# A change to a kernel

A Trainium2 kernel in Tile. Each change is traced through the code before it is run; then its result is given, and at the end why.

## The kernel

This version passes the check below. Parts that the changes do not touch are left out, as marked.

~~~python
from contextlib import ExitStack
import concourse.bass as bass
import concourse.tile as tile
from concourse import mybir
from concourse._compat import with_exitstack
from concourse.masks import make_identity
F32 = mybir.dt.float32
I32 = mybir.dt.int32
AF = mybir.ActivationFunctionType
ALU = mybir.AluOpType
AX = mybir.AxisListType
PSUM = bass.MemoryType.PSUM
DRAM = bass.MemoryType.DRAM
P = 128
H = W = 64
HW = H * W
HP = WP = H + 2
TAPS = 9
CH = 512
NCH = HW // CH
NE = 4
TOPK = 2
GN_EPS = 1e-5
BN_EPS = 1e-5
REACH = 2.0
SW = 8
NS = W // SW
NB = HW // NS // P
# ... lines 29 to 45 left out
NQ = HP * WP // P
TQ = 4
MARGIN = WP + 1
@with_exitstack
def deform_moe_conv(
# ... lines 51 to 62 left out
    expert_w: bass.AP,
    expert_b: bass.AP,
    shared_w: bass.AP,
# ... lines 66 to 70 left out
):
    nc = tc.nc
    B = x.shape[0]
    const = ctx.enter_context(tc.tile_pool(name="const", bufs=1))
    small = ctx.enter_context(tc.tile_pool(name="small", bufs=2))
    ydram = ctx.enter_context(tc.tile_pool(name="ydram", bufs=1, space=DRAM))
    gsel = const.tile([P, 32, 4], F32, name="gsel")
# ... lines 78 to 85 left out
    )
    gsel = gsel.rearrange("p a b -> p (a b)")
    nhalf = const.tile([P, 1], F32, name="nhalf")
    nc.gpsimd.memset(nhalf, -0.5)
    ident = const.tile([P, P], F32, name="ident")
    make_identity(nc, ident)
    db_sb = const.tile([P, 1], F32, name="db_sb")
    gamma_sb = const.tile([P, 1], F32, name="gamma_sb")
    beta_sb = const.tile([P, 1], F32, name="beta_sb")
    offb_sb = const.tile([P, 1], F32, name="offb_sb")
    lower = const.tile([P, NE, NE], F32, name="lower")
    nc.gpsimd.memset(lower, 1.0)
    nc.gpsimd.affine_select(
        out=lower, in_=lower, compare_op=ALU.is_gt, fill=0.0, base=0,
        pattern=[[1, NE], [-1, NE]], channel_multiplier=0,
    )
    gw_sb = const.tile([P, NE], F32, name="gw_sb")
    gb_sb = const.tile([P, NE], F32, name="gb_sb")
# ... lines 104 to 123 stand in the diff
        nc.vector.tensor_tensor(d, mv[:, 0:1], pm[:, 0:1], ALU.subtract)
        e = small.tile([P, 1], F32, name="e")
        nc.vector.scalar_tensor_tensor(e, d, d, mv[:, 1:2], ALU.mult, ALU.add)
        yield
        pv = ps.tile([P, CH], F32, name="pv", tag=tag)
        nc.tensor.matmul(pv[:, 0:1], lhsT=gsel, rhs=e, start=True, stop=True)
        gm = small.tile([P, 1], F32, name="gm")
        nc.vector.tensor_tensor(gm, mv[:, 0:1], d, ALU.subtract)
        scale = small.tile([P, 1], F32, name="scale")
        rsqrt(scale, pv[:, 0:1], GN_EPS)
        yield
        shift = small.tile([P, 1], F32, name="shift")
        nc.vector.scalar_tensor_tensor(shift, gm, -1.0, scale, ALU.mult, ALU.mult)
        pooled = small.tile([P, 1], F32, name="pooled")
        nc.vector.tensor_tensor(pooled, d, scale, ALU.mult)
        made.extend((scale, shift, pooled, gm))
    def idle(n):
        for _ in range(n):
            yield
    def padded(pool, name):
        t = pool.tile([P, HP, WP], F32, name=name)
        nc.vector.memset(t[:, 0, :], 0.0)
        nc.vector.memset(t[:, HP - 1, :], 0.0)
        nc.vector.memset(t[:, 1 : HP - 1, 0:1], 0.0)
        nc.vector.memset(t[:, 1 : HP - 1, WP - 1 : WP], 0.0)
        return t
    def by_windows():
        with ExitStack() as st:
            a1 = st.enter_context(tc.tile_pool(name="a1", bufs=1))
            a2 = st.enter_context(tc.tile_pool(name="a2", bufs=2))
            a3 = st.enter_context(tc.tile_pool(name="a3", bufs=3))
            a4 = st.enter_context(tc.tile_pool(name="a4", bufs=2))
            a5 = st.enter_context(tc.tile_pool(name="a5", bufs=2))
            a6 = st.enter_context(tc.tile_pool(name="a6", bufs=1))
            dram = st.enter_context(tc.tile_pool(name="dram", bufs=1, space=DRAM))
            ps_a = st.enter_context(tc.tile_pool(name="ps_a", bufs=2, space=PSUM))
            ps_o = st.enter_context(tc.tile_pool(name="ps_o", bufs=1, space=PSUM))
            ps_v = st.enter_context(tc.tile_pool(name="ps_v", bufs=3, space=PSUM))
            ps_y = st.enter_context(tc.tile_pool(name="ps_y", bufs=1, space=PSUM))
            st.enter_context(tc.manual_schedule())
            offw_sb = a6.tile([P, TAPS, 32], F32, name="offw_sb")
            dw_sb = a6.tile([P, TAPS, P], F32, name="dw_sb")
            base = a6.tile([P, 32], F32, name="base")
            grid = a6.tile([P, HAT], F32, name="grid")
            xs = a1.tile([P, HP, W], F32, name="xs")
            part = lambda c: xs[:, 1 + 8 * c : 9 + 8 * c, :].rearrange("p h w -> p (h w)")
            warm = const.tile([P, 1], F32, name="warm")
            nc.scalar.activation(warm, nhalf, AF.Sigmoid)
            for c in range(NCH):
# ... lines 173 to 207 left out
            def load(b, engine, n):
                for c in range(0, NCH, n):
                    engine.dma_start(
                        out=xs[:, 1 + 8 * c : 1 + 8 * (c + n), :].rearrange("p h w -> p (h w)"),
                        in_=x[b, :, c * CH : (c + n) * CH],
                    )
                    yield
            def positions(b, h):
                if h == 0:
                    made[b] = (
                        a2.tile([P, 2, NB, 4, 32], F32, name="om"),
                        a2.tile([P, NS, TAPS, NB], F32, name="msk"),
                    )
                return made[b]
            def transform(h, vt, *engines):
                e1, e2, e0, e3 = engines
                n = W // 4
                c0 = W // 2 * h
                even = lambda a, m: xs[:, :, c0 + a : c0 + a + 2 * m - 1 : 2]
                odd = lambda a, m: xs[:, :, c0 + a + 1 : c0 + a + 2 * m : 2]
                e1.tensor_tensor(vt[:, 1], even(0, n), odd(0, n), ALU.add)
                e2.tensor_tensor(vt[:, 2], odd(0, n), even(0, n), ALU.subtract)
                yield
                if h == 0:
                    e0.tensor_tensor(
                        vt[:, 0, :, 1:], odd(0, n - 1), odd(2, n - 1), ALU.subtract
                    )
                    e0.tensor_scalar(vt[:, 0, :, 0:1], odd(0, 1), -1.0, None, ALU.mult)
                    e3.tensor_tensor(vt[:, 3], even(0, n), even(2, n), ALU.subtract)
                else:
                    e0.tensor_tensor(vt[:, 0], odd(-2, n), odd(0, n), ALU.subtract)
                    e3.tensor_tensor(
                        vt[:, 3, :, : n - 1], even(0, n - 1), even(2, n - 1), ALU.subtract
                    )
                    e0.tensor_copy(vt[:, 3, :, n - 1 : n], even(2 * n - 2, 1))
# ... lines 243 to 256 left out
            def offsets(pc):
                half = a1.tile([P, H, SW // 2], F32, name="ohalf")
# ... lines 259 to 271 left out
            def turn(oc):
                po = ps_a.tile([P, NB, 4, 32], F32, name="po", tag="aux")
# ... lines 274 to 279 left out
            def reaches(b, h, flat):
                nc.vector.tensor_reduce(
                    reach[:, 2 * b + h : 2 * b + h + 1], flat[:, :, 0:18], AX.XY, ALU.max,
                    apply_absolute_value=True,
                )
            def place(b, h, flat):
                nc.vector.tensor_tensor(
                    made[b][0][:, h].rearrange("p a b c -> p (a b) c"), flat,
                    base.unsqueeze(1).to_broadcast([P, 4 * NB, 32]), ALU.add,
                )
            def mask(b, h):
                om, msk = made[b]
# ... lines 292 to 295 left out
            def table(b, engine, ps, tag):
                v = tables[b % 2].rearrange("(x r) (y c) -> r x y c", r=2, c=P)
                pairs = HP // 2
                for j0 in range(0, pairs, 4):
                    n = min(4, pairs - j0)
                    px = ps.tile([P, 4, P], F32, name="px", tag=tag)
                    for i in range(n):
                        r = 2 * (j0 + i)
                        nc.tensor.transpose(
                            px[:, i, :],
                            xs[:, r : r + 2, :].rearrange("p h w -> p (h w)"), ident,
                        )
                    tq = a2.tile([P, 4, P], F32, name="tq", bufs=5)
                    nc.scalar.copy(tq[:, :n, :], px[:, :n, :])
                    for r in range(2):
                        engine.dma_start(
                            out=v[r, 3 : 3 + W, 1 + j0 : 1 + j0 + n, :],
                            in_=tq[r * W : (r + 1) * W, :n, :],
                        )
                    yield
                tabled.add(b)
            def prepare(b):
                pace = 1 if b == 1 else 2
                stats = small.tile([P, NCH, 6], F32, name="stats")
                for c in range(NCH):
                    nc.vector.bn_stats(stats[:, c, :], part(c))
# ... lines 322 to 328 stand in the diff
                for c in range(NCH):
                    nc.scalar.activation(
                        part(c), part(c), AF.Identity, bias=shift, scale=scale
                    )
                    yield
                def half(h):
                    positions(b, h)
                    vt = a1.tile([P, 4, HP, W // 4], F32, name="vt")
                    yield from transform(h, vt, nc.vector, nc.gpsimd, nc.vector, nc.gpsimd)
                    if h == 1 and b + 1 < B:
                        loading.append(later(b + 1))
                    yield from idle(3)
                    got = []
                    for _ in convolve(vt, got):
                        yield from idle(pace)
                    for oc in offsets(*got):
                        yield
                    yield from idle(3)
                    flat = turn(oc)
                    reaches(b, h, flat)
                    place(b, h, flat)
                    yield
                    mask(b, h)
                    yield
                yield from half(0)
                yield from idle(2)
                for _ in table(b, nc.gpsimd, ps_a, "aux"):
                    yield from idle(pace)
                yield from half(1)
            def later(b):
                yield from idle(6)
                yield from load(b, nc.gpsimd, 2)
            def begin(coming):
                stats = small.tile([P, NCH, 6], F32, name="stats")
# ... lines 363 to 369 stand in the diff
                        nc.scalar.activation(
                            part(c), part(c), AF.Identity, bias=shift, scale=scale
                        )
                    else:
                        nc.vector.tensor_scalar(
                            part(c), part(c), scale, shift, ALU.mult, ALU.add
                        )
                positions(0, 0)
                tabling = table(0, nc.sync, ps_v, "pv")
                for _ in range(4):
                    next(tabling)
                vt = a1.tile([P, 4, HP, W // 4], F32, name="vt")
                run(transform(0, vt, nc.vector, nc.vector, nc.vector, nc.gpsimd))
                got = []
                for _ in convolve(vt, got):
                    for _ in range(2):
                        next(tabling, None)
                n = 4 * HP * W // 4
                vt = a5.tile([P, TAPS, CH], F32, name="val").rearrange("p k n -> p (k n)")
                vt = vt[:, :n].rearrange("p (k r t) -> p k r t", k=4, r=HP)
                run(transform(1, vt, nc.vector, nc.vector, nc.vector, nc.vector))
                run(load(1, nc.gpsimd, 2))
                wins[0] = windows(0)
                for oc in offsets(*got):
                    pass
# ... lines 395 to 398 left out
                next(hatting)
                mask(0, 0)
                for _ in range(2):
                    next(coming)
                run(hatting)
                smats[0] = matrix()
                room = a5.tile([P, TAPS, CH], F32, name="val").rearrange("p k n -> p (k n)")
# ... lines 406 to 408 left out
                room = a1.tile([P, 4, HP, W // 4], F32, name="vt")
                room = room.rearrange("p k r t -> p (k r t)")
                tps = [a3.tile([P, NSP], F32, name="tp") for _ in range(NQC - 1)]
# ... lines 412 to 418 left out
                got = []
# ... lines 420 to 449 left out
            def windows(i):
# ... lines 451 to 453 left out
                for h in range(2):
                    n = WIN // 2
                    src = bass.AP(
# ... lines 457 to 534 left out
            made = {}
# ... lines 536 to 553 left out
            def run(steps):
                for _ in steps:
                    pass
# ... lines 557 to 564 left out
            coming = rest()
# ... lines 566 to 594 left out
                            py = ps_y.tile([P, CH], F32, name="py")
# ... lines 596 to 609 left out
    def by_gathering():
        with ExitStack() as st:
            a1 = st.enter_context(tc.tile_pool(name="f1", bufs=1))
            a2 = st.enter_context(tc.tile_pool(name="f2", bufs=2))
# ... lines 614 to 617 left out
            ps_x = st.enter_context(tc.tile_pool(name="fx", bufs=1, space=PSUM))
            ps_t = st.enter_context(tc.tile_pool(name="ft", bufs=2, space=PSUM))
            ps_y = st.enter_context(tc.tile_pool(name="fy", bufs=2, space=PSUM))
            offw_sb = a1.tile([P, TAPS, 32], F32, name="foffw_sb")
            nc.sync.dma_start(out=offw_sb, in_=off_w)
            dw_sb = a1.tile([P, TAPS, P], F32, name="fdw_sb")
            nc.sync.dma_start(out=dw_sb, in_=dw)
            pad = padded(a1, "fpad")
            base = a1.tile([P, NT, 27], F32, name="fbase")
            gi = a1.tile([P, NT, 3, 3], I32, name="gi", tag="fl_i")
            bb = a1.tile([P, 27], F32, name="bb")
            nc.sync.dma_start(out=bb, in_=off_row.partition_broadcast(P))
            for half in range(2):
                rows = slice(64 * half, 64 * half + 64)
                nc.gpsimd.iota(
                    gi[rows], pattern=[[2, NT], [1, 3], [0, 3]], base=half - 1,
# ... lines 634 to 636 left out
            gj = a1.tile([P, NT, 3, 3], I32, name="gj", tag="fl_i")
            for half in range(2):
                rows = slice(64 * half, 64 * half + 64)
                nc.gpsimd.iota(
                    gj[rows], pattern=[[0, NT], [0, 3], [1, 3]], base=-1, channel_multiplier=1
# ... lines 642 to 644 left out
            nc.vector.tensor_tensor(
                base, base, bb.unsqueeze(1).to_broadcast([P, NT, 27]), ALU.add
            )
            table = dram.tile([MARGIN + HP * WP, 4 * P], F32, name="ftable")
            v = table.rearrange("r (s c) -> r s c", c=P)
            stat_d = dram.tile([B, P, NCH * 6], F32, name="stat_d")
            rest = HP * WP - NQ * P
            zeros = a1.tile([MARGIN, P], F32, name="fzeros")
            nc.gpsimd.memset(zeros, 0.0)
            for s in range(4):
                nc.sync.dma_start(out=v[:MARGIN, s, :], in_=zeros)
                r0 = MARGIN + NQ * P - s // 2 * WP - s % 2
                end = MARGIN + HP * WP
                nc.sync.dma_start(out=v[r0 : r0 + rest, s, :], in_=zeros[:rest])
                if r0 + rest < end:
                    nc.sync.dma_start(out=v[r0 + rest : end, s, :], in_=zeros[: end - r0 - rest])
            with tc.For_i(0, B, 1) as b:
                nc.sync.dma_start(
                    out=pad[:, 1 : H + 1, 1 : W + 1],
                    in_=x[bass.ds(b, 1)].rearrange("o c (h w) -> (o c) h w", w=W),
                )
                stats = small.tile([P, NCH, 6], F32, name="fstats")
# ... lines 667 to 673 stand in the diff
                    part = pad[:, 1 + 8 * c : 9 + 8 * c, 1 : W + 1]
                    nc.scalar.activation(part, part, AF.Identity, bias=shift, scale=scale)
                wts = a1.tile([P, NT, TAPS, 4], F32, name="wts")
                idx = a1.tile([P, NT, TAPS], I32, name="idx")
                for h in range(2):
                    po = ps_o.tile([P, TH, 32], F32, name="po")
                    for c in range(TH // TPC):
                        pc = ps_o.tile([32, CH], F32, name="pc")
                        r = 8 * (h * (TH // TPC) + c)
                        for k in range(TAPS):
                            ky, kx = divmod(k, 3)
                            nc.tensor.matmul(
                                pc,
                                lhsT=offw_sb[:, k, :],
                                rhs=pad[:, r + ky : r + ky + 8, kx : kx + W],
                                start=(k == 0),
                                stop=(k == TAPS - 1),
                            )
                        oc = a2.tile([32, CH], F32, name="oc", bufs=1)
# ... lines 693 to 698 left out
                    ts = slice(h * TH, (h + 1) * TH)
                    om = a1.tile([P, TH, 27], F32, name="fom")
                    nc.vector.tensor_tensor(om, po[:, :, 0:27], base[:, ts, :], ALU.add)
# ... lines 702 to 704 left out
                    nc.vector.tensor_scalar(pos, pos, -1.0, float(H), ALU.max, ALU.min)
                    fl_i = a1.tile([P, TH, 18], I32, name="fl_i")
                    nc.vector.tensor_copy(fl_i, pos)
                    fl = a1.tile([P, TH, 18], F32, name="fl")
                    nc.vector.tensor_copy(fl, fl_i)
                    up = a1.tile([P, TH, 18], F32, name="up")
                    nc.vector.tensor_tensor(up, fl, pos, ALU.is_gt)
                    nc.vector.tensor_tensor(fl, fl, up, ALU.subtract)
                    nc.vector.tensor_scalar(fl, fl, float(H - 1), None, ALU.min)
                    nc.vector.tensor_tensor(pos, pos, fl, ALU.subtract)
                    nc.vector.tensor_scalar(up, pos, -1.0, 1.0, ALU.mult, ALU.add)
                    lin = a1.tile([P, TH, TAPS], F32, name="lin")
                    nc.vector.scalar_tensor_tensor(
                        lin, fl[:, :, 0:9], float(WP), fl[:, :, 9:18], ALU.mult, ALU.add
                    )
                    nc.vector.tensor_scalar(
                        idx[:, ts, :], lin, float(MARGIN + WP + 1), None, ALU.add
# ... lines 722 to 734 left out
                for q in range(0, NQ, TQ):
                    n = min(TQ, NQ - q)
                    tq = a2.tile([P, TQ, P], F32, name="ftq")
                    px = ps_x.tile([P, 4, P], F32, name="px")
# ... lines 739 to 742 left out
                    for s in range(4):
                        r0 = MARGIN + q * P - s // 2 * WP - s % 2
# ... lines 745 to 749 left out
                for g in range(NCH):
                    py = ps_y.tile([P, CH], F32, name="py")
                    for k in range(TAPS):
                        pt = ps_t.tile([P, TPC, P], F32, name="pt")
                        for j in range(TPC):
# ... lines 755 to 765 left out
                            nc.scalar.activation(
                                acc, quad[:, 0:P], AF.Copy, scale=wts[:, t, k, 0:1]
                            )
                            for s in range(1, 4):
                                nc.vector.scalar_tensor_tensor(
                                    acc, quad[:, s * P : (s + 1) * P], wts[:, t, k, s : s + 1],
                                    acc, ALU.mult, ALU.add,
                                )
                            nc.tensor.transpose(pt[:, j, :], acc, ident)
                        val = ap4.tile([P, CH], F32, name="fval", bufs=2)
                        nc.scalar.copy(val, pt.rearrange("p j c -> p (j c)"))
                        nc.tensor.matmul(
                            py, lhsT=dw_sb[:, k, :], rhs=val, start=(k == 0),
                            stop=(k == TAPS - 1),
                        )
                    y = ap4.tile([P, NS, 8, SW], F32, name="fyt", bufs=2)
                    nc.scalar.activation(
                        y.rearrange("p s r c -> p r s c"),
                        py.rearrange("p (r s c) -> p r s c", r=8, s=NS),
                        AF.Identity, bias=db_sb,
                    )
                    nc.vector.bn_stats(yst[:, g, :], y.rearrange("p s r c -> p (s r c)"))
                    nc.sync.dma_start(
                        out=y_g[bass.ds(b, 1)].rearrange(
                            "o c (s r) -> (o c) s r", s=NS
                        )[:, :, 64 * g : 64 * g + 64],
                        in_=y.rearrange("p s r c -> p s (r c)"),
                    )
                nc.sync.dma_start(
                    out=stat_d[bass.ds(b, 1)].rearrange("o p n -> (o p) n"),
                    in_=yst.rearrange("p a b -> p (a b)"),
                )
            for b in range(B):
                nc.sync.dma_start(
                    out=ystats[:, b * NCH : (b + 1) * NCH, :].rearrange("p a b -> p (a b)"),
# ... lines 801 to 895 stand in the diff
                mine = biased.unsqueeze(2).to_broadcast([P, NE, NE])
# ... lines 897 to 905 stand in the diff
                wd = small.tile([P, NE], F32, name="wd")
                nc.vector.scalar_tensor_tensor(
                    wd, rank, TOPK - 0.5, score, ALU.is_lt, ALU.mult
                )
# ... lines 910 to 1022 stand in the diff
    with tc.If(is_far > 0):
        by_gathering()
        mixtures(y_g)
def kernel(**inputs):
    import numpy as _np
    import concourse.bacc as _bacc
    import concourse.tile as _tile
    from concourse import mybir as _mybir
    from concourse.bass_utils import run_bass_kernel_spmd as _run
    a = {k.replace("_conv_", "_"): _np.asarray(v) for k, v in inputs.items()}
    x = a["x"]
    batch, ch, hh, ww = x.shape
    rows = list(range(0, 18, 2)) + list(range(1, 18, 2)) + list(range(18, 27))
    taps = lambda w: w.reshape(w.shape[0], w.shape[1], 9)
    off_w = _np.zeros((ch, 9, 32), x.dtype)
    off_w[:, :, :27] = taps(a["L0_off_w"])[rows].transpose(1, 2, 0)
    off_b = _np.zeros((4, 32), x.dtype)
    off_b[:, :27] = a["L0_off_b"][rows]
    pix, tap = _np.arange(P)[:, None], _np.arange(9)[None, :]
    wbase = _np.zeros((P, 32), x.dtype)
    wbase[:, 0:9] = pix // SW % 2 + tap // 3 + 2
    wbase[:, 9:18] = pix % SW + tap % 3 + 2
    q = _np.arange(WR)
    wgrid = _np.concatenate([q % 4 * 2 + q // 4, _np.arange(WCX)]).astype(x.dtype)
    laid = [
# ... lines 1048 to 1050 left out
        ("dw", taps(a["L0_w"]).transpose(1, 2, 0)),
# ... lines 1052 to 1057 left out
        ("expert_w", a["L1_expert_w"].reshape(4, ch, ch, 9).transpose(2, 0, 3, 1)),
        ("expert_b", a["L1_expert_b"].T),
        ("shared_w", taps(a["L1_shared_w"]).transpose(1, 2, 0)),
        ("shared_b", a["L1_shared_b"].reshape(-1, 1)),
        ("off_row", a["L0_off_b"][rows].reshape(1, 27)),
# ... lines 1063 to 1084 left out
~~~

## The check

Each version is built for the chip and then run in the instruction-level simulator with its race detector on. The run must end, and the outputs must be finite and agree with the reference within bounds. A version can fail by a data race, a semaphore race, a deadlock, NaN or inf, wrong values, a read of memory that it has not written, or a refusal by the build. The simulator fills memory that was never written with NaN and refuses most reads of bytes that still belong to an earlier tile. Tile gives a tile its slot at its first write; tiles of one tag take their slots in the order in which the code first writes them, while other ready work may be reordered; a deadlock over slots is found when the kernel is built.

## Change 1, to the kernel above

~~~diff
--- before.py
+++ after.py
@@ -104,20 +104,16 @@
     gbias_sb = const.tile([P, NE], F32, name="gbias_sb")
     eb_sb = const.tile([P, NE], F32, name="eb_sb")
     sb_sb = const.tile([P, 1], F32, name="sb_sb")
-    border = const.tile([P, 2 * WP], F32, name="border")
-    nc.gpsimd.memset(border, 0.0)
     y_w = [ydram.tile([P, HW], F32, name=f"y_w{b}") for b in range(B)]
     y_g = ydram.tile([B, P, HW], F32, name="y_g")
     ystats = const.tile([P, B * NCH, 6], F32, name="ystats")
+    xmv = const.tile([P, B, 2], F32, name="xmv")
     reach = const.tile([P, B * 2], F32, name="reach")
     def rsqrt(dst, var, eps):
         ve = small.tile([P, 1], F32, name="ve")
         nc.vector.tensor_scalar(ve, var, eps, None, ALU.add)
         nc.gpsimd.tensor_tensor(dst, ve, nhalf, ALU.pow)
-    def group_affine(stats, ps, tag, made):
-        mv = small.tile([P, 2], F32, name="mv")
-        nc.vector.bn_aggr(mv, stats)
-        yield
+    def group_affine(mv, ps, tag, made):
         pm = ps.tile([P, CH], F32, name="pm", tag=tag)
         nc.tensor.matmul(pm[:, 0:1], lhsT=gsel, rhs=mv[:, 0:1], start=True, stop=True)
         d = small.tile([P, 1], F32, name="d")
@@ -322,7 +318,9 @@
                     yield
                 yield from idle(2 if b > 1 else 1)
                 affine = []
-                for _ in group_affine(stats, ps_a, "aux", affine):
+                nc.vector.bn_aggr(xmv[:, b, :], stats)
+                yield from idle(2)
+                for _ in group_affine(xmv[:, b, :], ps_a, "aux", affine):
                     yield from idle(2)
                 scale, shift = affine[:2]
                 yield
@@ -363,7 +361,8 @@
                 for c in range(NCH):
                     nc.vector.bn_stats(stats[:, c, :], part(c))
                 affine = []
-                run(group_affine(stats, ps_a, "aux", affine))
+                nc.vector.bn_aggr(xmv[:, 0, :], stats)
+                run(group_affine(xmv[:, 0, :], ps_a, "aux", affine))
                 scale, shift = affine[:2]
                 for c in range(NCH):
                     if c in (1, 4, 6):
@@ -667,7 +666,9 @@
                 for c in range(NCH):
                     nc.vector.bn_stats(stats[:, c, :], pad[:, 1 + 8 * c : 9 + 8 * c, 1 : W + 1])
                 affine = []
-                for _ in group_affine(stats, ps_x, "px", affine):
+                mv = small.tile([P, 2], F32, name="fmv")
+                nc.vector.bn_aggr(mv, stats)
+                for _ in group_affine(mv, ps_x, "px", affine):
                     pass
                 scale, shift = affine[:2]
                 for c in range(NCH):
@@ -801,95 +802,44 @@
                     in_=stat_d[b],
                 )
     def mixtures(ys):
-        ymv = const.tile([P, 2], F32, name="ymv")
-        nc.vector.bn_aggr(ymv, ystats)
-        yscale = const.tile([P, 1], F32, name="yscale")
-        rsqrt(yscale, ymv[:, 1:2], BN_EPS)
-        nc.vector.tensor_tensor(yscale, yscale, gamma_sb, ALU.mult)
-        yshift = const.tile([P, 1], F32, name="yshift")
-        nc.vector.tensor_tensor(yshift, ymv[:, 0:1], yscale, ALU.mult)
-        nc.vector.tensor_tensor(yshift, beta_sb, yshift, ALU.subtract)
         with ExitStack() as st:
-            b0 = st.enter_context(tc.tile_pool(name="b0", bufs=4))
+            b4 = st.enter_context(tc.tile_pool(name="b4", bufs=4))
             b1 = st.enter_context(tc.tile_pool(name="b1", bufs=1))
             b2 = st.enter_context(tc.tile_pool(name="b2", bufs=2))
             b3 = st.enter_context(tc.tile_pool(name="b3", bufs=3))
             ps_s = st.enter_context(tc.tile_pool(name="ps_s", bufs=2, space=PSUM))
-            ps_m = st.enter_context(tc.tile_pool(name="ps_m", bufs=3, space=PSUM))
-            sw_sb = b1.tile([P, TAPS, P], F32, name="sw_sb")
-            ew_sb = b1.tile([P, NE, TAPS, P], F32, name="ew_sb")
+            ps_m = st.enter_context(tc.tile_pool(name="ps_m", bufs=2, space=PSUM))
+            st.enter_context(tc.manual_schedule())
             QR = 16
-            RC = 8
+            NQ = H // QR
+            QN = QR * W
+            TW = W // 4
             VR = H // 2 + 2
+            ORDER = (1, 3, 2, 4, 0, 5)
+            def run(steps):
+                for _ in steps:
+                    pass
             def load(b, q):
-                yt = b0.tile([P, NS, QR * SW], F32, name="yt")
+                yt = b4.tile([P, NS, QR * SW], F32, name="yt")
                 nc.sync.dma_start(
                     out=yt,
                     in_=ys[b].rearrange("p (s n) -> p s n", s=NS)[
                         :, :, q * QR * SW : (q + 1) * QR * SW
                     ],
                 )
-                xt = b0.tile([P, QR, W], F32, name="xt")
-                nc.sync.dma_start(
-                    out=xt.rearrange("p h w -> p (h w)"),
-                    in_=x[b, :, q * QR * W : (q + 1) * QR * W],
-                )
-                return yt, xt
-            def residual(b, made):
-                add = nc.gpsimd if b else nc.vector
-                early = b > 1
-                stats = small.tile([P, NCH, 6], F32, name="stats")
-                x1 = b3.tile([P, HP, WP], F32, name="x1")
-                loads = [load(b, 0), load(b, 1)]
-                yield
-                for q in range(H // QR):
-                    yt, xt = loads[q]
-                    part = x1[:, 1 + q * QR : 1 + (q + 1) * QR, 1 : W + 1]
-                    nc.scalar.activation(
-                        part.rearrange("p r (s c) -> p r s c", c=SW),
-                        yt.rearrange("p s (r c) -> p r s c", c=SW),
-                        AF.Relu, bias=yshift, scale=yscale,
-                    )
-                    yield
-                    add.tensor_tensor(part, part, xt, ALU.add)
-                    if q + 2 < H // QR:
-                        loads.append(load(b, q + 2))
-                        if b == 0 and q == 1:
-                            nc.sync.dma_start(out=sw_sb, in_=shared_w)
-                            nc.sync.dma_start(out=ew_sb, in_=expert_w)
-                    yield
-                    for c in range(2):
-                        nc.vector.bn_stats(
-                            stats[:, 2 * q + c, :], part[:, c * RC : (c + 1) * RC, :]
-                        )
-                    yield from idle(2 if early else 1)
-                affine = []
-                for _ in group_affine(stats, ps_s, "pss", affine):
-                    yield from idle(3 if early else 1)
-                scale, _, pooled, gm = affine
-                yield from idle(2 if early else 0)
+                return yt.rearrange("p s (r c) -> p s r c", c=SW)
+            def quarter(x1, q):
+                return x1[:, q * QN : (q + 1) * QN]
+            def in_strips(part):
+                return part.rearrange("p (r s c) -> p s r c", s=NS, c=SW)
+            def gate(got):
                 pg = ps_s.tile([P, NE], F32, name="pg", tag="pss")
                 nc.tensor.matmul(
-                    pg, lhsT=pooled.to_broadcast([P, P]), rhs=gw_sb, start=True, stop=True
-                )
-                nc.scalar.activation(
-                    x1[:, 0 : HP : HP - 1, :], border.rearrange("p (a b) -> p a b", a=2),
-                    AF.Identity, bias=gm,
-                )
-                nc.scalar.activation(
-                    x1[:, 1 : HP - 1, 0 : WP : WP - 1],
-                    border[:, : 2 * H].rearrange("p (a b) -> p a b", b=2), AF.Identity, bias=gm,
-                )
-                gm2 = small.tile([P, 1], F32, name="gm2")
-                nc.vector.tensor_scalar(gm2, gm, -2.0, None, ALU.mult)
-                wmix = b2.tile([P, TAPS, P], F32, name="wmix")
-                nc.vector.tensor_scalar(wmix, sw_sb, scale, None, ALU.mult)
-                yield
+                    pg, lhsT=got["pooled"].to_broadcast([P, P]), rhs=gw_sb, start=True, stop=True
+                )
                 score = small.tile([P, NE], F32, name="score")
                 nc.vector.tensor_tensor(score, pg, gb_sb, ALU.add)
                 nc.scalar.activation(score, score, AF.Sigmoid)
-                v0 = b3.tile([P, 4, VR, W // 2], F32, name="v")
-                differences(x1, v0, 0)
                 yield
                 biased = small.tile([P, NE], F32, name="biased")
                 nc.vector.tensor_tensor(biased, score, gbias_sb, ALU.add)
@@ -897,9 +847,9 @@
                 others = biased.unsqueeze(1).to_broadcast([P, NE, NE])
                 ahead = small.tile([P, NE, NE], F32, name="ahead")
                 nc.vector.tensor_tensor(ahead, others, mine, ALU.is_equal)
-                nc.vector.tensor_tensor(ahead, ahead, lower, ALU.mult)
                 more = small.tile([P, NE, NE], F32, name="more")
                 nc.vector.tensor_tensor(more, others, mine, ALU.is_gt)
+                nc.vector.tensor_tensor(ahead, ahead, lower, ALU.mult)
                 nc.vector.tensor_tensor(ahead, ahead, more, ALU.add)
                 rank = small.tile([P, NE], F32, name="rank")
                 nc.vector.tensor_reduce(rank, ahead, AX.X, ALU.add)
@@ -910,113 +860,246 @@
                 tot = small.tile([P, 1], F32, name="tot")
                 nc.vector.tensor_reduce(tot, wd, AX.X, ALU.add)
                 nc.vector.reciprocal(tot, tot)
-                nc.vector.tensor_scalar(wd, wd, tot, None, ALU.mult)
+                got["wd"] = b3.tile([P, NE], F32, name="wds")
+                nc.vector.tensor_scalar(got["wd"], wd, tot, got["scale6"], ALU.mult, ALU.mult)
+                yield
                 mb = small.tile([P, NE], F32, name="mb")
                 nc.vector.tensor_tensor(mb, eb_sb, wd, ALU.mult)
-                bmix = small.tile([P, 1], F32, name="bmix")
-                nc.vector.tensor_reduce(bmix, mb, AX.X, ALU.add)
-                nc.vector.tensor_tensor(bmix, bmix, sb_sb, ALU.add)
-                nc.vector.tensor_scalar(wd, wd, scale, None, ALU.mult)
+                bsum = small.tile([P, 1], F32, name="bsum")
+                nc.vector.tensor_reduce(bsum, mb, AX.X, ALU.add)
+                got["bmix"] = b3.tile([P, 1], F32, name="bmix")
+                nc.vector.scalar_tensor_tensor(
+                    got["bmix"], bsum, tot, sb_sb, ALU.mult, ALU.add
+                )
+            def transform(got, h):
+                img = got["x1"][:, 31 * h * W : (31 * h + VR - 1) * W]
+                img = img.rearrange("p (r w) -> p r w", w=W)
+                v = b3.tile([P, 6, VR, TW], F32, name="v")
+                nc.gpsimd.memset(v[:, :, (VR - 1) * h, :], 0.0)
+                vi = v[:, :, 1 - h : VR - h, :]
+                d = b1.tile([P, VR - 1, W], F32, name="d")
+                nc.vector.tensor_tensor(
+                    d[:, :, 1 : W - 1], img[:, :, 2:W], img[:, :, 0 : W - 2], ALU.subtract
+                )
+                yield
+                a = b1.tile([P, VR - 1, TW, 2], F32, name="a")
+                x4 = img.rearrange("p r (t k) -> p r t k", k=4)
+                nc.vector.scalar_tensor_tensor(
+                    a, x4[:, :, :, 0:2], -4.0, x4[:, :, :, 2:4], ALU.mult, ALU.add
+                )
+                yield
+                d4 = d.rearrange("p r (t k) -> p r t k", k=4)
+                for k, c in ((3, 2.0), (4, -2.0)):
+                    nc.vector.scalar_tensor_tensor(
+                        vi[:, k], d4[:, :, :, 1], c, d4[:, :, :, 2], ALU.mult, ALU.add
+                    )
+                yield
+                gm = got["gm"]
+                nc.vector.tensor_scalar(d[:, :, 0:1], img[:, :, 1:2], gm, None, ALU.subtract)
+                nc.vector.tensor_scalar(
+                    d[:, :, W - 1 : W], img[:, :, W - 2 : W - 1], -1.0, gm, ALU.mult, ALU.add
+                )
+                nc.vector.scalar_tensor_tensor(
+                    vi[:, 0:6:5].rearrange("p k r t -> p r t k"),
+                    d4[:, :, :, 0:2], -4.0, d4[:, :, :, 2:4], ALU.mult, ALU.add,
+                )
+                yield
+                a1, a2 = a[:, :, :, 0], a[:, :, :, 1]
+                nc.vector.tensor_tensor(vi[:, 2], a2, a1, ALU.subtract)
+                nc.vector.scalar_tensor_tensor(vi[:, 1], a1, got["gm6"], a2, ALU.add, ALU.add)
+                got["v"].append(v)
+            def weigh(got):
+                taps = got["wmix"].rearrange("p (y x) o -> p x y o", x=3)
+                g0, g1, g2 = (taps[:, i] for i in range(3))
+                u = b2.tile([P, 4, 3, P], F32, name="u")
+                for k, c, f in ((0, 1.0, 1.0), (2, 0.25, 0.5)):
+                    e = b1.tile([P, 3, P], F32, name="e")
+                    nc.vector.scalar_tensor_tensor(e, g0, c, g2, ALU.mult, ALU.add)
+                    for i in range(2):
+                        nc.vector.scalar_tensor_tensor(
+                            u[:, k + i], g1, f - 2 * f * i, e, ALU.mult, ALU.add
+                        )
+                    yield
+                got["u"] = {0: g0, 5: g2, **{k: u[:, k - 1] for k in range(1, 5)}}
+            def affine(got, mv):
+                made = []
+                for _ in group_affine(mv, ps_s, "pss", made):
+                    yield
+                scale, _, got["pooled"], got["gm"] = made
+                for name, src, c in (("gm6", got["gm"], 6.0), ("scale6", scale, 1 / 6)):
+                    got[name] = b3.tile([P, 1], F32, name=name)
+                    nc.vector.tensor_scalar(got[name], src, c, None, ALU.mult)
+                got["wmix"] = b2.tile([P, TAPS, P], F32, name="wmix")
+                nc.scalar.activation(got["wmix"], sw_sb, AF.Copy, scale=got["scale6"])
+            def residual(b):
+                got = image[b]
+                x1 = got["x1"] = b3.tile([P, HW], F32, name="x1")
+                yts = [load(b, q) for q in range(NQ)]
+                yield
+                rsum = small.tile([P, NQ], F32, name="rsum")
+                for q in range(NQ):
+                    nc.scalar.activation(
+                        in_strips(quarter(x1, q)), yts[q], AF.Relu, bias=yshift, scale=yscale,
+                        accum_out=rsum[:, q : q + 1],
+                    )
+                    if q % 2:
+                        half = slice((q - 1) * QN, (q + 1) * QN)
+                        nc.gpsimd.dma_start(out=x1[:, half], in_=x[b, :, half], accum_op=ALU.add)
+                    yield
+                yield from idle(2)
+                mv = small.tile([P, 2], F32, name="mv")
+                ymean = small.tile([P, 1], F32, name="ymean")
+                nc.vector.tensor_reduce(ymean, rsum, AX.X, ALU.add)
+                nc.vector.scalar_tensor_tensor(
+                    mv[:, 0:1], ymean, 1.0 / HW, xmv[:, b, 0:1], ALU.mult, ALU.add
+                )
+                minus = small.tile([P, 1], F32, name="minus")
+                nc.vector.tensor_scalar(minus, mv[:, 0:1], -1.0, None, ALU.mult)
+                yield from idle(2)
+                squares = small.tile([P, NQ], F32, name="squares")
+                for q in range(NQ):
+                    junk = b1.tile([P, QN], F32, name="junk")
+                    nc.scalar.activation(
+                        junk, quarter(x1, q), AF.Square, bias=minus,
+                        accum_out=squares[:, q : q + 1],
+                    )
+                    yield
+                yield
+                var = small.tile([P, 1], F32, name="var")
+                nc.vector.tensor_reduce(var, squares, AX.X, ALU.add)
+                nc.vector.tensor_scalar(mv[:, 1:2], var, 1.0 / HW, None, ALU.mult)
+                yield
+                for _ in affine(got, mv):
+                    yield from idle(2)
+                yield from idle(2)
+                for _ in gate(got):
+                    yield
                 yield
                 for e in range(NE):
                     nc.vector.scalar_tensor_tensor(
-                        wmix, ew_sb[:, e], wd[:, e : e + 1], wmix, ALU.mult, ALU.add
-                    )
-                    yield
-                sums(x1, v0, 0, gm2)
-                yield
-                taps = wmix.rearrange("p (y x) o -> p y x o", x=3)
-                u = b2.tile([P, 3, 3, P], F32, name="u")
-                even = b2.tile([P, 3, P], F32, name="even")
-                nc.vector.tensor_tensor(even, taps[:, :, 0], taps[:, :, 2], ALU.add)
-                nc.vector.tensor_tensor(u[:, 0], even, taps[:, :, 1], ALU.add)
-                nc.vector.tensor_tensor(u[:, 1], even, taps[:, :, 1], ALU.subtract)
-                nc.vector.tensor_scalar(u[:, 2], taps[:, :, 2], -1.0, None, ALU.mult)
-                made[b] = (
-                    x1, v0, gm2, bmix,
-                    lambda k, ky: taps[:, ky, 0] if k == 0 else u[:, k - 1, ky],
-                )
-            def differences(x1, v, r0):
-                rows = slice(r0, r0 + VR)
-                nc.vector.tensor_tensor(
-                    v[:, 0 : 4 : 3].rearrange("p k r t -> p r t k"),
-                    x1[:, rows, 0:W].rearrange("p r (t k) -> p r t k", k=2),
-                    x1[:, rows, 2 : W + 2].rearrange("p r (t k) -> p r t k", k=2),
-                    ALU.subtract,
-                )
-            def sums(x1, v, r0, gm2):
-                rows = slice(r0, r0 + VR)
-                nc.vector.scalar_tensor_tensor(
-                    v[:, 1], x1[:, rows, 1 : W : 2], gm2, x1[:, rows, 2 : W + 1 : 2],
-                    ALU.add, ALU.add,
-                )
-                nc.vector.tensor_tensor(
-                    v[:, 2], x1[:, rows, 2 : W + 1 : 2], x1[:, rows, 1 : W : 2], ALU.subtract
-                )
-            def second(x1, gm2, halves):
-                v1 = b3.tile([P, 4, VR, W // 2], F32, name="v")
-                differences(x1, v1, H // 2)
-                yield
-                sums(x1, v1, H // 2, gm2)
-                halves.append(v1)
-            def output(b, q, pm, x1, bmix, last):
-                half = b2.tile([P, RC, W // 2], F32, name="half")
-                nc.scalar.activation(half, pm[:, 1], AF.Identity, bias=bmix, scale=0.5)
-                yield
-                ot = b2.tile([P, RC, W // 2, 2], F32, name="ot", bufs=4)
-                for i, c in enumerate((0.5, -0.5)):
+                        got["wmix"], ew_sb[:, e], got["wd"][:, e : e + 1], got["wmix"],
+                        ALU.mult, ALU.add,
+                    )
+                    yield
+                yield from weigh(got)
+                got["v"] = []
+                yield from transform(got, 0)
+            def output(b, q, pm, got):
+                e = b2.tile([P, 2, QR, TW], F32, name="e13")
+                nc.scalar.activation(e[:, 0], pm[:, 0], AF.Identity, bias=got["bmix"], scale=-1.0)
+                nc.scalar.activation(e[:, 1], pm[:, 1], AF.Copy, scale=-1.0)
+                yield
+                s = b2.tile([P, 2, QR, TW], F32, name="s")
+                nc.vector.tensor_tensor(s, e, pm[:, 2:4], ALU.subtract)
+                yield
+                d = b2.tile([P, 2, QR, TW], F32, name="ds")
+                nc.vector.tensor_tensor(d, e, pm[:, 2:4], ALU.add)
+                yield
+                ot = b3.tile([P, QR, TW, 4], F32, name="ot")
+                for i, r, c in ((2, s, -4.0), (1, d, -2.0), (0, s, -1.0), (3, d, -8.0)):
                     nc.vector.scalar_tensor_tensor(
-                        ot[:, :, :, i], pm[:, 2], c, half, ALU.mult, ALU.add
-                    )
-                yield
-                for i in range(2):
-                    nc.vector.tensor_tensor(ot[:, :, :, i], ot[:, :, :, i], pm[:, 3 * i], ALU.add)
-                yield
-                ot = ot.rearrange("p r t k -> p r (t k)")
+                        ot[:, :, :, i], r[:, 1], c, r[:, 0], ALU.mult, ALU.add
+                    )
+                    if i == 1:
+                        yield
+                for i, k, c in ((0, 4, 1.5), (3, 5, 6.0)):
+                    nc.vector.scalar_tensor_tensor(
+                        ot[:, :, :, i], pm[:, k], c, ot[:, :, :, i], ALU.mult, ALU.add
+                    )
+                yield
+                ot = ot.rearrange("p r t k -> p (r t k)")
+                last = b == B - 1 and q >= NQ - 2
                 (nc.vector if last else nc.gpsimd).tensor_tensor(
-                    ot, ot, x1[:, 1 + q * RC : 1 + (q + 1) * RC, 1 : W + 1], ALU.add
-                )
-                nc.sync.dma_start(
-                    out=out[b, :, q * RC * W : (q + 1) * RC * W],
-                    in_=ot.rearrange("p r w -> p (r w)"),
-                )
-            made = {}
-            coming = {0: residual(0, made), 1: residual(1, made)}
-            st.enter_context(tc.manual_schedule())
-            def run(steps):
-                for _ in steps:
-                    pass
-            run(coming.pop(0))
+                    ot, ot, quarter(got["x1"], q), ALU.add
+                )
+                nc.sync.dma_start(out=out[b, :, q * QN : (q + 1) * QN], in_=ot)
+            image = [{} for _ in range(B)]
+            got = image[0]
+            x1 = got["x1"] = b3.tile([P, HW], F32, name="x1")
+            yts = []
+            for q in range(NQ):
+                yts.append(load(0, q))
+                nc.sync.dma_start(out=quarter(x1, q), in_=x[0, :, q * QN : (q + 1) * QN])
+            sw_sb = b1.tile([P, TAPS, P], F32, name="sw_sb")
+            ew_sb = b1.tile([P, NE, TAPS, P], F32, name="ew_sb")
+            nc.sync.dma_start(out=sw_sb, in_=shared_w)
+            nc.sync.dma_start(out=ew_sb, in_=expert_w)
+            ymv = b1.tile([P, 2], F32, name="ymv")
+            nc.vector.bn_aggr(ymv, ystats)
+            yscale = b1.tile([P, 1], F32, name="yscale")
+            rsqrt(yscale, ymv[:, 1:2], BN_EPS)
+            nc.vector.tensor_tensor(yscale, yscale, gamma_sb, ALU.mult)
+            yshift = b1.tile([P, 1], F32, name="yshift")
+            nc.vector.tensor_tensor(yshift, ymv[:, 0:1], yscale, ALU.mult)
+            nc.vector.tensor_tensor(yshift, beta_sb, yshift, ALU.subtract)
+            for q in range(NQ):
+                nc.scalar.activation(yts[q], yts[q], AF.Relu, bias=yshift, scale=yscale)
+            for q in range(NQ):
+                part = in_strips(quarter(x1, q))
+                (nc.gpsimd if q > 1 else nc.vector).tensor_tensor(part, part, yts[q], ALU.add)
+            second = residual(1)
+            for _ in range(9):
+                next(second)
+            stats = small.tile([P, NCH, 6], F32, name="stats")
+            for c in range(NCH):
+                nc.vector.bn_stats(stats[:, c, :], x1[:, c * CH : (c + 1) * CH])
+            mv = small.tile([P, 2], F32, name="mv")
+            nc.vector.bn_aggr(mv, stats)
+            got["v"] = []
+            turning = transform(got, 0)
+            next(turning)
+            for _ in affine(got, mv):
+                next(turning)
+            gating = gate(got)
+            next(gating)
+            next(turning)
+            run(gating)
+            taps = got["wmix"].rearrange("p (y x) o -> p x y o", x=3)
+            for i in (0, 2, 1):
+                for e in range(NE):
+                    nc.vector.scalar_tensor_tensor(
+                        taps[:, i], ew_sb[:, e].rearrange("p (y x) o -> p x y o", x=3)[:, i],
+                        got["wd"][:, e : e + 1], taps[:, i], ALU.mult, ALU.add,
+                    )
+            run(turning)
+            run(weigh(got))
+            coming = {1: second}
             before = iter(())
             for b in range(B):
                 if b in coming:
                     run(coming.pop(b))
-                x1, v0, gm2, bmix, weight = made.pop(b)
-                halves = [v0]
-                late = second(x1, gm2, halves)
-                for q in range(H // RC):
-                    if q == 4:
+                got = image[b]
+                if b + 2 < B:
+                    coming[b + 2] = residual(b + 2)
+                late = transform(got, 1)
+                plan = [(q, k) for q in range(NQ) for k in ORDER]
+                if b == 0:
+                    early = [(q, k) for q in range(2) for k in (0, 5)]
+                    plan = early + [s for s in plan if s not in early]
+                pms, left = {}, {q: 6 for q in range(NQ)}
+                for n, (q, k) in enumerate(plan):
+                    if n == 11 or q == 2:
                         run(late)
-                        if b + 2 < B:
-                            coming[b + 2] = residual(b + 2, made)
-                    v = halves[q // 4]
-                    pm = ps_m.tile([P, 4, RC, W // 2], F32, name="pm")
-                    for k in (1, 2, 0, 3):
-                        for ky in range(3):
-                            r = RC * (q % 4) + ky
-                            nc.tensor.matmul(
-                                pm[:, k],
-                                lhsT=weight(k, ky),
-                                rhs=v[:, k, r : r + RC, :],
-                                start=(ky == 0),
-                                stop=(ky == 2),
-                            )
-                        next(before, None)
-                        for steps in coming.values():
-                            next(steps, None)
-                    if q in (0, 1):
+                    if q not in pms:
+                        pms[q] = ps_m.tile([P, 6, QR, TW], F32, name="pm")
+                    for ky in range(3):
+                        r = QR * (q % 2) + ky
+                        nc.tensor.matmul(
+                            pms[q][:, ORDER.index(k)],
+                            lhsT=got["u"][k][:, ky],
+                            rhs=got["v"][q // 2][:, k, r : r + QR, :],
+                            start=(ky == 0),
+                            stop=(ky == 2),
+                        )
+                    next(before, None)
+                    if n % 2:
                         next(late, None)
-                    before = output(b, q, pm, x1, bmix, b == B - 1 and q >= 6)
+                    for steps in coming.values():
+                        next(steps, None)
+                    left[q] -= 1
+                    if not left[q]:
+                        run(before)
+                        before = output(b, q, pms.pop(q), got)
             run(before)
     is_far = by_windows()
     mixtures(y_w)
~~~

### Trace

1. Hunks in order.
 - Constants: `border` goes; `xmv` [P,B,2] arrives in `const`; `group_affine` takes `mv` and loses its first yield.
 - `prepare`, `begin`: `bn_aggr` writes `xmv[:, b, :]`.
 - Gathering: new tag `fmv`.
 - `mixtures`: pools `b4` (4), `b1`, `b2`, `b3` (3), `ps_s` (2), `ps_m` (3 to 2), and `manual_schedule` from the start.
 - `x1` is now unpadded [P,HW]; `v` is [P,6,34,16]; `pm` is [P,6,16,16]; the row convolution is a six-product transform; `residual` adds x by an accumulating DMA; the driver starts `residual(b + 2)` at the head of image b.

2. PSUM. One `pm` is 6·256·4 = 6144 B, three banks; two make 6, and `pss` takes 2: 8 of 8. Each product fills 1 KiB, so two share a bank. Could `start` of the second spoil the first? The three `ky` matmuls of one product run together, and the Trainium skill (PSUM) states that `first_mm` clears bits, not data, so the finished product stays.

3. SBUF of the large tiles: x1 49152, v 39168, yt 16384, sw 4608, ew 18432, d and a 12672, junk 4096, e 1536, wmix 9216, u 12288, e13/s/ds 12288, ot 12288: 192128 B. Usable is about 212,800 B, which leaves about 20,700 B for small constants. The printed constants are far below that.

4. Transform algebra, inputs d0..d5 = x[4t-1..4t+4]. `vi[:, 0:6:5]` gives 4d0-5d2+d4 and 4d1-5d3+d5. `vi[3]` gives 2(d3-d1)+(d4-d2), and `vi[4]` has the sign turned. `a` gives d3-4d1 and d4-4d2; their sum has coefficient sum -6, hence `gm6`. The edge columns of `d` use `gm`. Weights: wmix is g/6; products 1 and 2 come out negated and `output` uses scale -1 with a subtraction. y0 = s0-s1+1.5·p0, y1 = d0-2·d1, y2 = s0-4·s1, y3 = d0-8·d1+6·p5. All agree with the four-output, three-tap form.

5. Rows. h=0: image rows 0..32 go to v rows 1..33, row 0 is zero. h=1: image rows 31..63 go to v rows 0..32, row 33 is zero. The last read is 16+2..33. Every row has a writer.

6. Statistics. `xmv[:, b, :]` comes from raw x, before the in-place Identity. Mean = sum(relu)/HW + mean(x); `minus` feeds Square; the sum over HW is the variance. `accum_op=ALU.add` is issued on `nc.gpsimd`, the queue the skill's DMA page requires for accumulation.

7. `pm` slots, b=0. q0 ends at n=7; its output advances at n=8..11 and is run out at n=11; q2 first writes at n=12. q1's output is run out at n=17, before q3 at n=18. For b≥1, q1 opens at n=6, after the `run(before)` of n=5. Each slot is free in code order.

8. `v` slots (3). In image 1: 1h0 and 1h1 are live, and 2h0 opens at next #31, n=6. 0h0 and 0h1 have had all their matmuls, so this holds.

9. Tag `mv` in `small` (2). Image 1 writes it at #8, image 0 after that, image 2 at n=7, while image 1 still reads its own at #18 (n=8). Image 0's tile has no accesses left, so a slot is free if slots come from a free pool, as they do.

10. Tag `x1` in `b3` (3). Images 0, 1 and 2 take the three slots: image 2 writes at b=0, n=1. At the head of b=1, `coming[b + 2] = residual(b + 2)` makes image 3, if B ≥ 4. Its nexts at b=1: n=0 loads yt; n=1 runs `nc.scalar.activation(in_strips(quarter(x1, 0)), ...)`, the first write of image 3's `x1`. Has image 0 let its slot go?

11. `before` at the start of b=1 is `output(0, 3, ...)`, created at b=0, n=23 and not advanced. Its yields: n=0 e, n=1 s, n=2 ds, n=3 two ot columns, n=4 the rest, and n=5 `tensor_tensor(ot, ot, quarter(got["x1"], q), ALU.add)`. `last` is false, so that is GpSimd. Image 0's last read of `x1` is issued at n=5, the new tile's first write at n=1. Images 1 and 2 are still needed, so no other slot is free.

12. Is this only a delay? ScalarE at n=1 waits for GpSimd's add of n=5. GpSimd at n=2 has `nc.gpsimd.dma_start(out=x1[:, half], in_=x[b, :, half], accum_op=ALU.add)` of image 3 (q=1), which needs ScalarE's writes of n=1 and n=2. Under `manual_schedule` in code order, that DMA stands ahead of the add on GpSimd's queue. ScalarE waits for GpSimd's later add, and GpSimd waits for ScalarE: a cycle. The removed driver made `residual(b + 2)` at `q == 4`, when the previous image's last output had been run out. That distance is gone.

13. The value of B is not printed. `2 if b > 1 else 1` in `prepare` shows B ≥ 3; with B = 3 no image 3 exists and the cycle does not arise. A batch of 4 is the natural reading.

14. Image 0's start: `turning` has three nexts by the end of `affine`; the fourth reads `gm`, already set. `gm6` is read in `run(turning)`, later. `scale6` precedes `gate`'s second part. `late` is run out at n=11, before `got["v"][1]`.

15. Weighing. Algebra, rows, banks, space and statistics close. What remains is the fourth `x1`, whose first write is issued four steps before the old tile's last read, with a GpSimd DMA between them that depends on that write. For B ≥ 4 and code-order issue the build should find a slot deadlock. The doubt lies in B and in how strictly the manual schedule keeps order.

Verdict before the run: it deadlocks (chance of passing: 30 in 100).

### Result

The version deadlocked.

~~~text
DeadlockException: Deadlock detected!
Tile x1_9881 (needed by I-9901, InstActivation from kernel.py::941) is waiting for a slot of tag 'x1' (without tag= or offset=, a tile's tag is its name) of pool 'b3' (bufs=3); all of that tag's slots are held by x1_9406, x1_9441, x1_9567.
Tile d_9954 (needed by I-9955, InstTensorTensor from kernel.py::881) is waiting for a slot of tag 'd' (without tag= or offset=, a tile's tag is its name) of pool 'b1' (bufs=1); all of that tag's slots are held by d_9897.
If the tiles on a line above must be live at the same time, raise bufs= for their tag or give some of them another tag.
  line 1164, in kernel: with _tile.TileContext(nc) as tc:
~~~

## Trying a fix

Steps 10 to 12 found the `x1` half: x1_9881 is image 3's, and I-9901 the activation of b=1, n=1. The `d` line is a second cycle that no step found. `residual(2)` starts at b=0, n=0, so its 31st advance, at b=1, n=6, writes d_9954 (I-9955). d_9897 belongs to `late`, advanced at n=1, 3, 5, 7, 9; its fourth advance, n=7, still uses `d`, on the same Vector queue. `a` would follow: written at n=7, the old one read at n=9. The head-of-image `coming[b + 2] = residual(b + 2)` sets off both. A repair must start it after n=5 and move advance 31 past n=9. A fourth `x1` needs 16384 of the about 20,700 B left, too tight beside the constants and small tiles, and leaves `d` stuck.

~~~diff
--- before.py
+++ after.py
@@ -1070,6 +1070,4 @@
                     run(coming.pop(b))
                 got = image[b]
-                if b + 2 < B:
-                    coming[b + 2] = residual(b + 2)
                 late = transform(got, 1)
                 plan = [(q, k) for q in range(NQ) for k in ORDER]
@@ -1079,4 +1077,6 @@
                 pms, left = {}, {q: 6 for q in range(NQ)}
                 for n, (q, k) in enumerate(plan):
+                    if n == 6 and b + 2 < B:
+                        coming[b + 2] = residual(b + 2)
                     if n == 11 or q == 2:
                         run(late)
~~~

Image 3's first `x1` write moves to b=1, n=7, after image 0's add at n=5. Advance 31 moves to n=12, after `late` ends at n=9, so `d` and `a` close; advance 35 falls at n=16, before the next image. `wmix` of image 2 moves to b=1, n=1, past image 0's matmuls. No tile is added. The risk is a hidden second fault, such as wrong values, which the deadlock kept from being tested. Chance of passing: 77 in 100.

The patched version passed the check.

The patched version passes; it was not run on a chip. The patch cures both cycles by starting `residual(b + 2)` six trips later, which gives up that much overlap and no slot. "must start it after n=5 and move advance 31 past n=9" is too strict: by count a start at n=4 puts the `x1` write at n=5, behind the add of that trip, and advance 31 at n=10. For the scratch tiles, advance 31 at n=8 would do: advance 32 then writes `a` at n=9, behind the last read by `late` in that trip. Such a start was not tried.

## Why change 1 failed

With `manual_schedule`, work issues in code order (rule from the code, borne out by the message). When no other slot of the tag is free, a new tile's first write must therefore not stand ahead of the old tile's last access if anything queued before that access waits for the write, or if both are on one engine's queue.

The first case is `x1`, with the accumulating DMA in between; the second is `d`, with both on VectorE.

Before the change `residual(b + 2)` was made at `q == 4`, right after `run(late)`. By then the previous image's last output had been run out, and this image's own second half was finished.

On a chip. The build stops while the instructions are being ordered, so no program exists and nothing reaches a chip.

The trace in hindsight. Steps 10 to 12 decided the `x1` cycle and hold on recount.

Step 15 is false in "What remains is the fourth `x1`": the one-slot tag `d` closes a cycle as well. Step 8 had the number "#31, n=6" but tested only `v`.

Step 13 rested on an unprinted B and called 4 "the natural reading"; `x1_9881` against three held tiles settles B of at least 4. The limit "For B ≥ 4" in step 15 is too narrow all the same: the `d` cycle needs only image 2, so a batch of 3 would deadlock too. The doubt in step 15 over how strictly the manual schedule keeps order is settled for this build as well. The space sum of 192128 B and the `pm` slot trips hold on recount, and the patched version, which changes neither, passed.

To carry over. When generators advanced in lockstep under a manual schedule are started earlier, tabulate for every shared tag the trip of each new tile's first write against the last access of the tile whose slot it takes (the first to come free, not always the oldest), one-slot scratch such as `d` included. Then look for an instruction queued before that read which depends on that write, or for the write ahead of the read on the same queue.
